# A change to a kernel

A Trainium2 kernel in Tile for eight cores. Each change is traced through the code before it is run; then its result is given, and at the end why.

## The inputs

From the reference program:

~~~python
kernel_name = 'mk_decoder_preln_d1_seqx_r4_d85932'
~~~

The reference program's inputs, by name, type and shape, before any split over the cores:

~~~text
x: bfloat16 [4, 512, 256]
ctx_1024: bfloat16 [4, 64, 256]
L0_attn_query_proj: bfloat16 [16, 16, 256]
L0_attn_key_proj: bfloat16 [16, 16, 256]
L0_attn_value_proj: bfloat16 [16, 64, 256]
L0_attn_output_proj: bfloat16 [256, 16, 64]
L0_xattn_fm_w: bfloat16 [16, 16]
L0_xattn_fm_b: bfloat16 [16]
L0_xattn_fc_w: bfloat16 [256, 512]
L0_xattn_fc_b: bfloat16 [256]
L0_ffn_W_r: bfloat16 [256, 256]
L0_ffn_W_k: bfloat16 [256, 256]
L0_ffn_W_v: bfloat16 [256, 256]
L0_ffn_mu_r: bfloat16 [256]
L0_ffn_mu_k: bfloat16 [256]
~~~

## The kernel

This version passes the check below.

~~~python
import ml_dtypes
import numpy as np
import concourse.bass as bass
from concourse import mybir
from concourse.libnrt import (
    PhysicalAddress,
    get_dma_mask_from_physical,
    logical_to_physical_core_id,
)
F = mybir.ActivationFunctionType
A = mybir.AluOpType
X = mybir.AxisListType.X
BF = mybir.dt.bfloat16
F32 = mybir.dt.float32
HF = mybir.dt.float16
POOL = mybir.EngineType.Pool
B_WO, B_FC, B_WV, B_RK, NB = 0, 8, 12, 14, 22
def input_shard_spec():
    ab = ("core_a", "core_b")
    every = ("core_a", "core_b", "hbm")
    return {
        "x": (ab, None, None),
        "ctx_1024": (ab, None, None),
        "L0_attn_query_proj": (None, "hbm", None),
        "L0_attn_key_proj": ("hbm", None, None),
        "L0_attn_value_proj": ("hbm", None, None),
        "L0_attn_output_proj": (every, None, None),
        "L0_xattn_fc_w": (every, None),
        "L0_ffn_W_r": (every, None),
        "L0_ffn_W_k": (every, None),
        "L0_ffn_W_v": (every, None),
    }
def _peer(arm, rank):
    lg = arm.logical - arm.logical % 8 + rank
    phys = logical_to_physical_core_id(lg % 128, arm.node_id_4, trn_type="TRN2")
    return PhysicalAddress.from_phys(phys), get_dma_mask_from_physical(arm.pa.phys, phys)
def _consts():
    c = np.zeros((128, 128 + 128 + 8 + 4 + 1), np.float32)
    i = np.arange(128)
    c[i, i] = 1.0
    c[:, 128:256] = i[:, None] // 16 == i[None, :] // 16
    c[:, 256:264] = i[:, None] // 16 == np.arange(8)[None, :]
    c[:, 264:268] = ((i[:, None] // 16) % 4 == np.arange(4)[None, :]) / 16.0
    c[:, 268] = np.where(i < 64, 1.0, -1.0)
    sel = np.zeros((128, 512), np.float32)
    for h in range(8):
        sel[h, 64 * h : 64 * h + 64] = -1.0
    return c.astype(ml_dtypes.bfloat16), sel.astype(ml_dtypes.bfloat16), np.eye(128, dtype=np.float16)
def kernel(tc, ins, outs):
    nc = tc.nc
    out = outs[0]
    cst_np, sel_np, idh_np = _consts()
    cst_d = nc.inline_tensor(cst_np, name="cst_tab")
    sel_d = nc.inline_tensor(sel_np, name="sel_tab")
    idh_d = nc.inline_tensor(idh_np, name="idh_tab")
    ALL = [list(range(8))]
    with (
        tc.sbuf_pool(name="w", bufs=1) as wp,
        tc.sbuf_pool(name="wk", bufs=2) as kp,
        tc.psum_pool(name="px", bufs=1) as px,
        tc.manual_schedule(),
    ):
        def T(shape, dt, name):
            return wp.tile(shape, dt, name=name)
        xn = T([128, 4, 256], BF, "xn")
        cst = T([128, 269], BF, "cst")
        idh_t = T([128, 128], HF, "idh")
        sel = T([128, 512], BF, "sel")
        wqk = T([128, 2, 256], BF, "wqk")
        wv = T([128, 4, 256], BF, "wv")
        wn = T([32, NB * 128], HF, "wn")
        wrk = T([32, 2, 256], HF, "wrk")
        mub = T([32, 2, 256], HF, "mub")
        fmw = T([16, 16], BF, "fmw")
        fmb_c = T([16, 1], BF, "fmb_c")
        fmb_r = T([1, 16], BF, "fmb_r")
        fcb = T([128, 256], BF, "fcb")
        one0 = T([128, 128], BF, "one0")
        mxT = T([128, 4, 128], BF, "mxT")
        mxp = T([128, 4, 128], BF, "mxp")
        ctx2 = T([128, 256], BF, "ctx2")
        xw = T([128, 2, 256], BF, "xw")
        g = T([128, 8, 2, 256], BF, "g")
        win = [T([128, 2, 256], HF, f"win{i}") for i in range(4)]
        all_w = T([128, 8, NB * 32], HF, "all_w")
        mine = T([128, NB * 32], HF, "mine")
        hrecv = T([128, 2], HF, "hrecv")
        hsend = T([128, 2], HF, "hsend")
        eps = T([128, 1], F32, "eps")
        ones = T([1, 128], BF, "ones")
        dum = T([128, 1], F32, "dum")
        zer = T([128, 512], BF, "zer")
        nc.vector.memset(fcb[:].bitcast(F32), 0.0)
        xr = ins["x"][0].rearrange("(t p) d -> p t d", p=128)
        nc.sync.dma_start(out=xn[:, 0:2, :], in_=xr[:, 0:2, :])
        nc.scalar.dma_start(out=xn[:, 2:4, :], in_=xr[:, 2:4, :])
        nc.sync.dma_start(out=cst[:], in_=cst_d[:, :])
        nc.scalar.dma_start(out=wqk[:, 1, :], in_=ins["L0_attn_key_proj"].rearrange("h k d -> (h k) d"))
        nc.sync.dma_start(out=wqk[:, 0, :], in_=ins["L0_attn_query_proj"].rearrange("k h d -> h k d"))
        nc.sync.dma_start(out=idh_t[:], in_=idh_d[:, :])
        nc.sync.dma_start(
            out=wv[:],
            in_=ins["L0_attn_value_proj"].rearrange("h v d -> (h v) d").rearrange("(t p) d -> p t d", p=128),
        )
        nc.gpsimd.dma_start(out=wn[:, 0:1024], in_=ins["L0_attn_output_proj"].rearrange("d h v -> d (h v)"))
        nc.gpsimd.dma_start(out=wn[:, 1024:1536], in_=ins["L0_xattn_fc_w"][:, :])
        nc.gpsimd.dma_start(out=wrk[:, 0, :], in_=ins["L0_ffn_W_r"][:, :])
        nc.gpsimd.dma_start(out=wrk[:, 1, :], in_=ins["L0_ffn_W_k"][:, :])
        nc.gpsimd.dma_start(
            out=mub[:, 0, :], in_=ins["L0_ffn_mu_r"].rearrange("(o p) -> o p", o=1).broadcast_to([32, 256])
        )
        nc.gpsimd.dma_start(
            out=mub[:, 1, :], in_=ins["L0_ffn_mu_k"].rearrange("(o p) -> o p", o=1).broadcast_to([32, 256])
        )
        nc.gpsimd.dma_start(out=wn[:, 1536:1792], in_=ins["L0_ffn_W_v"][:, :])
        nc.sync.dma_start(out=ctx2[0:64, :], in_=ins["ctx_1024"][0])
        nc.sync.dma_start(out=ctx2[64:128, :], in_=ins["ctx_1024"][0])
        nc.sync.dma_start(out=fmw[:], in_=ins["L0_xattn_fm_w"][:, :])
        nc.sync.dma_start(out=fmb_c[:], in_=ins["L0_xattn_fm_b"].rearrange("(p o) -> p o", o=1))
        nc.sync.dma_start(out=fmb_r[:], in_=ins["L0_xattn_fm_b"].rearrange("(o p) -> o p", o=1))
        nc.sync.dma_start(out=fcb[0:1, :], in_=ins["L0_xattn_fc_b"].rearrange("(o p) -> o p", o=1))
        nc.sync.dma_start(out=sel[:], in_=sel_d[:, :])
        pid = nc.sync.partition_id()
        half = pid & 1
        nc.sync.dma_start(out=xw[:], in_=ins["x"][0, bass.ds(half * 256, 256), :].rearrange("(t p) d -> p t d", p=128))
        ident = cst[:, 0:128]
        idh = idh_t[:]
        bmask = cst[:, 128:256]
        mk4 = cst[:, 264:268]
        nc.vector.memset(zer[:].bitcast(F32), 0.0)
        nc.vector.memset(eps[:], 1e-5)
        neg1 = T([128, 4], F32, "neg1")
        nc.vector.memset(neg1[:], -1.0)
        nc.scalar.activation(dum[:], eps[:], F.Abs_reciprocal_sqrt)
        nc.vector.memset(hrecv[:], 0.0)
        nc.vector.memset(ones[:], 1.0)
        vs = T([128, 8, 4, 2, 64], HF, "vs")
        for hi in range(2):
            nc.vector.memset(vs[:, hi::2, :, 1 - hi, :].bitcast(F32), 0.0)
        VB = T([128, 8, 2, 33], BF, "VB")
        cc_cm = tc.collective(
            replica_groups=ALL,
            shared_outs=[g[:], hrecv[:], all_w[:]] + [w_[:] for w_ in win],
            sems=8,
        )
        cc = cc_cm.__enter__()
        ps_cm = tc.psum_pool(name="ps", bufs=1)
        pp = ps_cm.__enter__()
        def S(shape=(128, 2, 512), dt=F32, name="s"):
            return pp.tile(list(shape), dt, name=name, tag="s", bufs=3)
        def O(shape=(128, 512), dt=F32, name="o"):
            return px.tile(list(shape), dt, name=name, tag="o", bufs=1)
        def PX(shape=(128, 512), dt=F32, name="o"):
            return px.tile(list(shape), dt, name=name, tag="x", bufs=1)
        def warm(n, dst, cols=512):
            for _ in range(n):
                nc.tensor.matmul(dst, zer[:, 0:128], zer[:, 0:cols])
        wt = PX(name="wt")
        warm(7, wt[:])
        mv = T([128, 4, 2], F32, "mv")
        rs = T([128, 4], F32, "rs")
        xh = T([128, 4, 256], HF, "xh")
        bn = T([128, 4, 6], F32, "bn")
        wqkT = T([128, 2, 2, 128], HF, "wqkT")
        wvT = T([128, 2, 512], HF, "wvT")
        xT = T([128, 2, 512], HF, "xT")
        def stats(t):
            nc.vector.bn_stats(bn[:, t, :], xn[:, t, :])
        def aggr(t):
            nc.vector.bn_aggr(mv[:, t, :], bn[:, t, :])
            nc.scalar.activation(rs[:, t : t + 1], mv[:, t, 1:2], F.Abs_reciprocal_sqrt, bias=eps[:])
        tpx = [S((128, 2, 256), HF, f"tpx{i}") for i in range(2)]
        def apply(t):
            nc.vector.tensor_scalar(
                xh[:, t, :], xn[:, t, :], mv[:, t, 0:1], rs[:, t : t + 1], op0=A.subtract, op1=A.mult
            )
        def tr_h(t):
            for b in range(2):
                nc.tensor.transpose(
                    tpx[t // 2][:, b, 128 * (t % 2) : 128 * (t % 2) + 128], xh[:, t, 128 * b : 128 * b + 128], idh
                )
        tpw = O((128, 2, 2, 128), BF, "tpw")
        for i in (1, 0):
            for b in range(2):
                nc.tensor.transpose(tpw[:, i, b, :], wqk[:, i, 128 * b : 128 * b + 128], ident)
        stats(0)
        stats(1)
        aggr(0)
        stats(2)
        aggr(1)
        stats(3)
        apply(0)
        tr_h(0)
        warm(1, wt[:])
        aggr(2)
        apply(1)
        tr_h(1)
        aggr(3)
        nc.scalar.copy(wqkT[:], tpw[:])
        nc.scalar.activation(dum[:], rs[:, 3:4], F.Exp, scale=-1.0)
        apply(2)
        tr_h(2)
        apply(3)
        def hmask(h, n=512):
            return cst[:, 256 + h : 257 + h].broadcast_to([128, n])
        qT = T([128, 512], HF, "qT")
        kT = T([128, 512], HF, "kT")
        kM = [T([128, 512], HF, f"kM{i}") for i in range(8)]
        pk_ = [O((128, 256), F32, "pk0"), S((128, 256), F32, "pk1")]
        pq_ = [PX((128, 256), F32, "pq0"), S((128, 256), F32, "pq1")]
        tpv = S((128, 2, 512), BF, "tpv")
        def proj(i, dst, hf):
            for b in range(2):
                nc.tensor.matmul(
                    dst, wqkT[:, i, b, :], xT[:, b, 256 * hf : 256 * hf + 256], start=b == 0, stop=b == 1
                )
        tr_h(3)
        warm(1, wt[:])
        nc.vector.tensor_copy(xT[:, :, 0:256], tpx[0][:])
        nc.vector.tensor_copy(xT[:, :, 256:512], tpx[1][:])
        proj(1, pk_[0][:], 0)
        proj(0, pq_[0][:], 0)
        proj(0, pq_[1][:], 1)
        proj(1, pk_[1][:], 1)
        for b in range(2):
            for r in range(4):
                nc.tensor.transpose(tpv[:, b, 128 * r : 128 * r + 128], wv[:, r, 128 * b : 128 * b + 128], ident)
        nc.vector.tensor_tensor(kM[0][:, 0:256], pk_[0][:], hmask(0, 256), op=A.mult)
        nc.vector.tensor_scalar(qT[:, 0:256], pq_[0][:], 0.25, None, op0=A.mult)
        nc.scalar.activation(qT[:, 256:512], pq_[1][:], F.Copy, scale=0.25)
        nc.vector.tensor_tensor(kM[0][:, 256:512], pk_[1][:], hmask(0, 256), op=A.mult)
        nc.vector.tensor_copy(wvT[:, 0, :], tpv[:, 0, :])
        for i in range(2):
            nc.scalar.copy(kT[:, 256 * i : 256 * i + 256], pk_[i][:])
        nc.scalar.copy(wvT[:, 1, :], tpv[:, 1, :])
        def emit_kM(h, parts=1):
            n = 512 // parts
            for i in range(parts):
                nc.gpsimd.tensor_tensor(kM[h][:, n * i : n * i + n], kT[:, n * i : n * i + n], hmask(h, n), op=A.mult)
        vN = T([128, 4, 8, 64], HF, "vN")
        def emit_v(t):
            vv = (PX if t % 2 else O)(name="vv")
            if t < 2:
                warm(2, vv[:])
            for b in range(2):
                nc.tensor.matmul(
                    vv[:], xT[:, b, 128 * t : 128 * t + 128], wvT[:, b, :], start=b == 0, stop=b == 1
                )
            dst = vN[:, t].rearrange("p h v -> p (h v)")
            (nc.vector.tensor_copy if t < 2 else nc.scalar.copy)(dst, vv[:])
        def wsl(blk):
            return all_w[:, :, 32 * blk : 32 * blk + 32]
        WK = T([128, 2, 2, 256], HF, "WK")
        def emit_w_fold():
            wab = wn[:, B_RK * 128 :].rearrange("p (a i c) -> p a i c", a=2, i=2)
            nc.gpsimd.tensor_tensor(wab[:, 0], wrk[:], mub[:], op=A.mult)
            nc.gpsimd.tensor_tensor(wab[:, 1], wrk[:], wab[:, 0], op=A.subtract)
            wvb = wn[:, B_WV * 128 : B_RK * 128]
            nc.gpsimd.tensor_scalar(wvb, wvb, 0.5, None, op0=A.mult)
        tws = {}
        def emit_w_pack0():
            tws["w"] = PX((128, NB, 32), HF, "tw")
            for j in range(NB):
                nc.tensor.transpose(tws["w"][:, j, :], wn[:, 128 * j : 128 * j + 128], idh[0:32, 0:32])
        def emit_w_pack1():
            nc.vector.tensor_copy(mine[:], tws["w"][:].rearrange("p a b -> p (a b)"))
            cc.remote_dma_broadcast_einops(all_w[:], mine[:], remote_sem=cc.sems[7], repeat="R p f -> S p R f")
        def emit_w_land():
            cc.wait_inc(cc.sems[7], 16, acquire=[all_w[:]])
            for ab in range(2):
                for c in range(2):
                    nc.gpsimd.tensor_copy(
                        WK[:, ab, c, :].rearrange("p (r j) -> p r j", r=8), wsl(B_RK + 4 * ab + 2 + c)
                    )
        B2 = T([128, 2, 2, 64], HF, "B2")
        bcol = T([128, 1], F32, "bcol")
        sgn = T([128, 1], F32, "sgn")
        KB = T([128, 4, 4, 64], BF, "KB")
        ctxT = T([128, 2, 128], HF, "ctxT")
        KT = T([128, 4, 64], BF, "KT")
        R16 = T([16, 8, 16], BF, "R16")
        FM = T([16, 8, 16], BF, "FM")
        br = T([128, 16, 16], BF, "br")
        def emit_ctx0():
            nc.gpsimd.tensor_copy(sgn[:], cst[:, 268:269])
            nc.gpsimd.tensor_copy(R16[:], ident[0:16, 0:16].unsqueeze(1).broadcast_to([16, 8, 16]))
            nc.gpsimd.tensor_copy(FM[:], fmw[:].unsqueeze(1).broadcast_to([16, 8, 16]))
            nc.gpsimd.tensor_copy(br[0:1], fmb_r[:].unsqueeze(1).broadcast_to([1, 16, 16]))
        def emit_ctx_t0():
            tws["c"] = PX((128, 2, 128), BF, "tw")
            for b in range(2):
                nc.tensor.transpose(tws["c"][:, b, :], ctx2[:, 128 * b : 128 * b + 128], ident)
        def emit_ctx_t1():
            nc.vector.tensor_copy(ctxT[:], tws["c"][:])
        def emit_ctx_b0():
            pc = tws["b"] = PX((128, 256), F32, "pc")
            r16 = R16[:].rearrange("p a b -> p (a b)")
            nc.tensor.matmul(pc[:, 0:128], FM[:].rearrange("p a b -> p (a b)"), r16)
            nc.tensor.matmul(pc[:, 128:129], r16, fmb_c[:])
        def emit_ctx_b1():
            pc = tws["b"]
            for s in range(2):
                nc.vector.scalar_tensor_tensor(
                    B2[:, :, s, :], pc[:, 0:128].rearrange("p (g e) -> p g e", g=2), 1.0 - 2 * s,
                    bmask.rearrange("p (g e) -> p g e", g=2), op0=A.mult, op1=A.mult,
                )
            nc.vector.tensor_tensor(bcol[:], pc[:, 128:129], sgn[:], op=A.mult)
        zs = T([128, 512], F32, "zs")
        def emit_ctx_z0():
            zc = tws["z"] = PX((128, 512), F32, "zc")
            for gq in range(4):
                nc.tensor.matmul(
                    zc[:, 256 + 64 * gq : 320 + 64 * gq], B2[:, gq % 2].rearrange("p s e -> p (s e)"),
                    ctxT[:, gq // 2, 0:64],
                )
            for b in range(2):
                zb = zc[:, 128 * b : 128 * b + 128]
                nc.tensor.matmul(zb, one0[:], br[:].rearrange("p a b -> p (a b)")[:, 0:128], start=True, stop=False)
                nc.tensor.matmul(
                    zb.rearrange("p (g e) -> p g e", g=2), ctxT[:, b, :], B2[:, :, 0, :], start=False, stop=True
                )
        def emit_ctx_z1():
            nc.vector.tensor_copy(zs[:], tws["z"][:])
        def emit_ctx_z2():
            zc = zs[:]
            nc.scalar.activation(KT[:].rearrange("p g k -> p (g k)"), zc[:, 256:512], F.Exp, bias=bcol[:])
            zv = zc[:, 0:256].rearrange("p (i h e) -> p i h e", i=8, h=2)
            for h in range(2):
                rows = slice(64 * h, 64 * h + 64)
                nc.scalar.activation(VB[rows, :, h, 0:16], zv[rows, :, h, :], F.Exp)
                nc.scalar.activation(VB[rows, :, h, 16:32], zv[rows, :, h, :], F.Exp, scale=-1.0)
        def emit_kb(gq):
            nc.gpsimd.tensor_tensor(
                KB[:, gq],
                KT[:, gq, :].unsqueeze(1).broadcast_to([128, 4, 64]),
                mk4.unsqueeze(2).broadcast_to([128, 4, 64]),
                op=A.mult,
            )
        sums = T([128, 8, 4], F32, "sums")
        rec = T([128, 8, 4], F32, "rec")
        nmx = T([128, 8, 4], F32, "nmx")
        E = [kp.tile([128, 4, 512], HF, name=f"E{i}", tag=f"E{i}", bufs=1) for i in range(3)]
        sc = {}
        def emit_S(gi):
            h, m2 = gi // 2, gi % 2
            if gi == 0:
                sc[gi] = [PX(name="sc")[:], O(name="sc")[:]]
            else:
                t = S(name="sc")
                sc[gi] = [t[:, 0, :], t[:, 1, :]]
                sc[gi, "t"] = t
            for j in range(2):
                m = 2 * m2 + j
                nc.tensor.matmul(sc[gi][j], kM[h][:, 128 * m : 128 * m + 128], qT[:])
        def emit_max(gi):
            h, m2 = gi // 2, gi % 2
            if gi == 0:
                for j in range(2):
                    nc.vector.tensor_reduce(nmx[:, h, j : j + 1], sc[gi][j], op=A.max, axis=X, negate=True)
            else:
                nc.vector.tensor_reduce(
                    nmx[:, h, 2 * m2 : 2 * m2 + 2], sc[gi, "t"][:], op=A.max, axis=X, negate=True
                )
        def emit_exp(gi):
            h, m2 = gi // 2, gi % 2
            for j in range(2):
                m = 2 * m2 + j
                nc.scalar.activation(
                    E[h % 3][:, m, :], sc[gi][j], F.Exp, bias=nmx[:, h, m : m + 1],
                    accum_out=sums[:, h, m : m + 1],
                )
        def emit_vs(h, eng, ms=slice(0, 4)):
            n = ms.stop - ms.start
            if h in (4, 5):
                nc.gpsimd.tensor_tensor(rec[:, h, ms], sums[:, h, ms], neg1[:], op=A.pow)
            else:
                nc.vector.reciprocal(rec[:, h, ms], sums[:, h, ms])
            eng.tensor_tensor(
                vs[:, h, ms, h % 2, :], vN[:, ms, h, :], rec[:, h, ms].unsqueeze(2).broadcast_to([128, n, 64]),
                op=A.mult,
            )
        po = [None]
        def emit_AV(h, ms=(0, 1, 2, 3), halves=(0, 1)):
            hi = h % 2
            if h < 6:
                if hi == 0 and ms[0] == 0:
                    po[0] = O(name="po")
                parts = [(po[0][:], slice(0, 512))]
            else:
                parts = []
                for i in halves:
                    if hi == 0 and ms[0] == 0:
                        po[0] = po[0] if i else {}
                        po[0][i] = S((128, 256), F32, "po")
                    parts.append((po[0][i][:], slice(256 * i, 256 * i + 256)))
            for m in ms:
                for p, sl in parts:
                    nc.tensor.matmul(
                        p, vs[:, h, m].rearrange("p a v -> p (a v)"), E[h % 3][:, m, sl],
                        start=hi == 0 and m == 0, stop=hi == 1 and m == 3,
                    )
        oTs = {}
        def emit_send(i):
            oT = kp.tile([128, 512], HF, name="oT")
            if i == 1:
                nc.scalar.copy(oT[:], po[0][:])
            elif i < 3:
                nc.vector.tensor_copy(oT[:], po[0][:])
            else:
                nc.vector.tensor_copy(oT[:, 0:256], po[0][0][:])
                nc.scalar.copy(oT[:, 256:512], po[0][1][:])
            oTs[i] = oT
        def emit_trig(i):
            oT = oTs[i]
            for arm in tc.SwitchCoreId([POOL]):
                me = arm.logical % 8
                q = me % 2
                pa, mask = _peer(arm, me ^ 1)
                assert mask == 0xFFFF
                cc.remote_dma_fused(
                    [
                        bass.RemoteDMATransfer(
                            dma_engine_mask=mk,
                            src=oT[:, 256 * hf : 256 * hf + 256],
                            dst=bass.Dst(win[i][:, q, :], rid=to.rid, pnc=to.pnc, write_sem=cc.sems[i].sem),
                        )
                        for mk, hf, to in ((0x00FF, 1 - q, pa), (0xFF00, q, arm.pa))
                    ]
                )
        def emit_recv(i):
            cc.wait_inc(cc.sems[i], 16, acquire=[win[i][:]])
        nc.gpsimd.memset(mxT[:], 0.0)
        nc.gpsimd.memset(mxp[:], 0.0)
        nc.gpsimd.memset(br[:], 0.0)
        nc.gpsimd.memset(one0[:], 0.0)
        nc.gpsimd.memset(one0[0:1, :], 1.0)
        nc.gpsimd.memset(VB[:], 0.0)
        nc.gpsimd.memset(VB[0:64, :, 0, 32:33], 1.0)
        nc.gpsimd.memset(VB[64:128, :, 1, 32:33], 1.0)
        emit_kM(1, 2)
        emit_kM(2)
        emit_w_fold()
        emit_kM(3)
        emit_S(0)
        emit_max(0)
        emit_S(1)
        emit_max(1)
        x1 = {}
        def emit_x1(t, pieces):
            if t not in x1:
                x1[t] = (PX if t == 1 else O)((128, 256), F32, f"x1{t}")
                nc.tensor.matmul(x1[t][:], ident, xw[:, t, :], start=True, stop=False, skip_group_check=True)
            for i in pieces:
                for q in range(2):
                    nc.tensor.matmul(
                        x1[t][:].rearrange("p (r j) -> p r j", r=8),
                        win[i][:, q, 128 * t : 128 * t + 128], wsl(B_WO + 4 * q + i),
                        start=False, stop=(i == 3 and q == 1), skip_group_check=True,
                    )
        for gi in range(16):
            h = gi // 2
            if gi + 2 < 16:
                emit_S(gi + 2)
            if gi == 4:
                emit_w_pack0()
                emit_AV(0)
            elif gi % 2 == 0 and gi > 5:
                emit_AV(h - 2, (2, 3))
            if gi == 13:
                emit_vs(6, nc.vector, slice(0, 2))
            elif gi == 14:
                emit_vs(6, nc.vector, slice(2, 4))
                emit_send(2)
                emit_trig(2)
            elif gi == 15:
                emit_vs(7, nc.vector, slice(0, 2))
            elif gi % 2 == 0 and h > 1:
                emit_vs(h - 1, nc.gpsimd)
                if 4 <= h + 3 < 8:
                    emit_kM(h + 3)
            emit_exp(gi)
            if gi == 3:
                emit_v(2)
                emit_v(3)
                emit_vs(0, nc.gpsimd)
                emit_kM(4)
            if gi + 2 < 16:
                emit_max(gi + 2)
            if gi == 1:
                emit_v(0)
                emit_v(1)
            if gi in (6, 10):
                emit_send((gi - 6) // 4)
            if gi in (8, 10):
                emit_trig((gi - 8) // 2)
            if gi == 4:
                emit_w_pack1()
            if gi % 2 == 1 and 1 < h < 7:
                emit_AV(h - 1, (0, 1))
            if gi == 5:
                emit_ctx0()
                emit_ctx_t0()
            elif gi == 6:
                emit_ctx_t1()
            elif gi == 8:
                emit_ctx_b0()
            elif gi == 9:
                emit_ctx_b1()
            elif gi == 10:
                emit_ctx_z0()
            elif gi == 11:
                emit_ctx_z1()
            elif gi == 12:
                emit_w_land()
                emit_recv(0)
            elif gi == 13:
                emit_recv(1)
            elif gi == 14:
                emit_AV(6, (0, 1), (0,))
                emit_x1(1, (0, 1))
            elif gi == 15:
                emit_AV(6, (0, 1), (1,))
                emit_AV(6, (2, 3))
                emit_AV(7, (0, 1))
                emit_recv(2)
        emit_ctx_z2()
        emit_kb(0)
        emit_kb(1)
        emit_vs(7, nc.vector, slice(2, 4))
        emit_AV(7, (2, 3))
        emit_send(3)
        emit_trig(3)
        emit_kb(2)
        emit_kb(3)
        ps_cm.__exit__(None, None, None)
        pq_cm = tc.psum_pool(name="pq", bufs=1)
        pq = pq_cm.__enter__()
        def BG(shape, dt, name):
            return pq.tile(list(shape), dt, name=name, tag="b", bufs=4)
        def O2(shape, dt, name):
            return pq.tile(list(shape), dt, name=name, tag="o2", bufs=2)
        emit_x1(1, (2,))
        emit_x1(0, (0, 1, 2))
        nc.scalar.activation(dum[:], sums[:, 7, 3:4], F.Abs_reciprocal_sqrt)
        emit_recv(3)
        emit_x1(1, (3,))
        emit_x1(0, (3,))
        TT = (1, 0)
        mv_ = {t: T([128, 2], F32, f"mvp{t}") for t in TT}
        rs_ = {t: T([128, 1], F32, f"rsp{t}") for t in TT}
        bn_ = {t: T([128, 6], F32, f"bnp{t}") for t in TT}
        xq = {t: T([128, 256], HF, f"xq{t}") for t in TT}
        def bn_st(t):
            nc.vector.bn_stats(bn_[t][:], x1[t][:])
            nc.vector.bn_aggr(mv_[t][:], bn_[t][:])
        def ln_ars(t):
            nc.scalar.activation(rs_[t][:], mv_[t][:, 1:2], F.Abs_reciprocal_sqrt, bias=eps[:])
        def ln_stats(t):
            bn_st(t)
            ln_ars(t)
        def ln_apply(t):
            nc.vector.tensor_scalar(xq[t][:], x1[t][:], mv_[t][:, 0:1], rs_[t][:], op0=A.subtract, op1=A.mult)
        def tr_x(t):
            tq = O2((128, 2, 128), HF, "tq")
            for b in range(2):
                nc.tensor.transpose(tq[:, b, :], xq[t][:, 128 * b : 128 * b + 128], idh)
            return tq
        def fill(n):
            w_ = O2((128, 512), F32, "wt2")
            warm(n, w_[:])
        qTt, oTt = {}, {}
        UN = [(t, b) for t in TT for b in range(2)]
        wt2 = BG((128, 512), F32, "wt2")
        warm(5, wt2[:])
        for t in TT:
            ln_stats(t)
        for t in TT:
            ln_apply(t)
        nc.scalar.activation(dum[:], rs_[0][:], F.Exp, scale=-1.0)
        sn = {u_: BG((128, 2, 256), F32, "sn") for u_ in UN}
        def fs(n):
            warm(n, sn[0, 1][:, 0, :], 256)
        for t in TT:
            tq = tr_x(t)
            if t == 1:
                fs(1)
            qTt[t] = kp.tile([128, 2, 128], HF, name="qTt")
            nc.vector.tensor_copy(qTt[t][:], tq[:])
        Q = {t: kp.tile([128, 4, 128], BF, name="Q") for t in TT}
        ET = {t: kp.tile([128, 8, 128], BF, name="ET") for t in TT}
        ob = {t: kp.tile([128, 2, 8, 32], BF, name="ob") for t in TT}
        st, u = {}, {}
        def emit_Q(t, b):
            zq = O2((128, 2, 128), F32, "zq")
            for g2 in range(2):
                nc.tensor.matmul(zq[:, g2, :], B2[:, g2].rearrange("p s e -> p (s e)"), qTt[t][:, b, :])
            nc.scalar.activation(Q[t][:, 2 * b : 2 * b + 2, :], zq[:], F.Exp, bias=bcol[:])
        def emit_sn(t, b):
            for g2 in range(2):
                gq = 2 * b + g2
                nc.tensor.matmul(sn[t, b][:, g2, :], Q[t][:, gq, :], KB[:, gq].rearrange("p h k -> p (h k)"))
            nc.vector.tensor_reduce(
                mxp[:, UN.index((t, b)), 0:8], sn[t, b][:].rearrange("p g (h k) -> p (g h) k", k=64), op=A.max, axis=X
            )
        def emit_tm(t, b, eng):
            tm = O2((128, 128), BF, "tm")
            nc.tensor.transpose(tm[:], mxp[:, UN.index((t, b)), :], ident)
            eng(mxT[0:8, UN.index((t, b)), :], tm[0:8, :])
        def emit_st_kb(t, b):
            st[t, b] = BG((128, 4, 128), F32, "st")
            for j in range(4):
                i = 4 * b + j
                c = 128 * (i % 2)
                nc.tensor.matmul(
                    st[t, b][:, j, :], KB[:, i // 2].rearrange("p h k -> p (h k)")[:, c : c + 128],
                    Q[t][:, i // 2, :], start=j == 0, stop=False, skip_group_check=True,
                )
        def emit_st_sel(t, b):
            for j in range(4):
                nc.tensor.matmul(
                    st[t, b][:, j, :], sel[:, 128 * j : 128 * j + 128], mxT[:, UN.index((t, b)), :], start=False, stop=True,
                    skip_group_check=True,
                )
            nc.scalar.activation(ET[t][:, 4 * b : 4 * b + 4, :], st[t, b][:], F.Exp)
        def fz(n, i=0):
            warm(n, ff[TT[i]][i][:], 256)
        def emit_u(t, b):
            u[t, b] = BG((128, 4, 66), F32, "u")
            for j in range(4):
                i = 4 * b + j
                nc.tensor.matmul(
                    u[t, b][:, j, :], ET[t][:, i, :], VB[:, i].rearrange("p h f -> p (h f)"),
                    start=True, stop=True, skip_group_check=True,
                )
        def emit_ob(t, b):
            ru = kp.tile([128, 8], F32, name="ru")
            uv = u[t, b][:].rearrange("p j (h f) -> p (j h) f", f=33)
            nc.vector.reciprocal(ru[:], uv[:, :, 32])
            nc.vector.tensor_tensor(
                ob[t][:, b], uv[:, :, 0:32], ru[:].unsqueeze(2).broadcast_to([128, 8, 32]), op=A.mult
            )
        def emit_to(t, b, eng):
            obf = ob[t][:].rearrange("p b h f -> p (b h f)")
            if b == 0:
                oTt[t] = kp.tile([128, 4, 128], BF, name="oTt")
            to = O2((128, 2, 128), BF, "to")
            for c in range(2):
                nc.tensor.transpose(to[:, c, :], obf[:, 256 * b + 128 * c : 256 * b + 128 * c + 128], ident)
            eng(oTt[t][:, 2 * b : 2 * b + 2, :], to[:])
        def emit_fc(t, b):
            for c in (2 * b, 2 * b + 1):
                nc.tensor.matmul(
                    x1[t][:].rearrange("p (r j) -> p r j", r=8), oTt[t][:, c, :], wsl(B_FC + c),
                    start=False, stop=c == 3, skip_group_check=True,
                )
        ff = {}
        act, dve = nc.scalar.copy, nc.vector.tensor_copy
        emit_Q(1, 0)
        emit_Q(1, 1)
        emit_sn(1, 0)
        emit_Q(0, 0)
        emit_sn(1, 1)
        emit_Q(0, 1)
        emit_sn(0, 0)
        emit_tm(1, 0, act)
        emit_st_kb(1, 0)
        emit_sn(0, 1)
        emit_tm(1, 1, act)
        emit_st_sel(1, 0)
        emit_st_kb(1, 1)
        emit_st_sel(1, 1)
        emit_tm(0, 0, dve)
        emit_st_kb(0, 0)
        emit_u(1, 0)
        emit_tm(0, 1, dve)
        emit_ob(1, 0)
        emit_st_sel(0, 0)
        emit_st_kb(0, 1)
        emit_u(1, 1)
        emit_ob(1, 1)
        emit_st_sel(0, 1)
        nc.scalar.activation(dum[:], ET[0][:, 7, 0:1], F.Abs_reciprocal_sqrt, bias=eps[:])
        emit_to(1, 0, dve)
        emit_u(0, 0)
        nc.tensor.matmul(x1[1][:], one0[:], fcb[:], start=False, stop=False, skip_group_check=True)
        nc.tensor.matmul(x1[0][:], one0[:], fcb[:], start=False, stop=False, skip_group_check=True)
        emit_ob(0, 0)
        emit_to(1, 1, dve)
        emit_fc(1, 0)
        emit_u(0, 1)
        ff[1] = [BG((128, 256), F32, "ff") for _ in range(2)]
        emit_ob(0, 1)
        emit_to(0, 0, act)
        emit_fc(1, 1)
        fz(1)
        bn_st(1)
        emit_to(0, 1, act)
        ln_ars(1)
        emit_fc(0, 0)
        emit_fc(0, 1)
        fz(1)
        xp = T([128, 2, 257], HF, "xp")
        y = T([128, 2, 256], BF, "y")
        kr_, th_ = {}, {}
        def emit_xp(t):
            tq = tr_x(t)
            if t == 1:
                nc.vector.tensor_copy(hsend[:], tq[:, :, 127])
            nc.vector.tensor_copy(xp[:, :, 1 + 128 * t : 129 + 128 * t], tq[:])
            if t == 1:
                for arm in tc.SwitchCoreId([POOL]):
                    me = arm.logical % 8
                    if me % 2 == 0:
                        pa, mask = _peer(arm, me ^ 1)
                        cc.remote_dma(
                            hrecv[:], hsend[:], remote_sem=cc.sems[4], pid=pa.pnc, routing_id=pa.rid,
                            dma_engine_mask=mask,
                        )
                    else:
                        cc.wait_inc(cc.sems[4], 16, acquire=[hrecv[:]])
        def emit_shift(t, ab, parts=(0, 1)):
            sl = slice(1 - ab + 128 * t, 129 - ab + 128 * t)
            if 0 in parts:
                for c in range(2):
                    for d in range(2):
                        nc.tensor.matmul(
                            ff[t][0][:, 128 * d : 128 * d + 128], WK[:, ab, c, 128 * d : 128 * d + 128],
                            xp[:, c, sl], start=ab + c + d == 0, stop=ab == 1 and c == 1, skip_group_check=True,
                        )
            if 1 in parts:
                for c in range(2):
                    nc.tensor.matmul(
                        ff[t][1][:].rearrange("p (r j) -> p r j", r=8), xp[:, c, sl],
                        wsl(B_RK + 4 * ab + c), start=ab + c == 0, stop=ab + c == 2,
                    )
        def emit_ka(t):
            kr_[t] = kp.tile([128, 256], F32, name="kr")
            nc.scalar.activation(kr_[t][:], ff[t][0][:], F.Relu)
            ka = kp.tile([128, 2, 128], BF, name="ka")
            nc.scalar.activation(ka[:].rearrange("p d n -> p (d n)"), kr_[t][:], F.Square)
            kr_[t] = ka
        def emit_th(t):
            th_[t] = kp.tile([128, 256], F32, name="th")
            nc.scalar.activation(th_[t][:], ff[t][1][:], F.Tanh, scale=0.5)
        def emit_out(t):
            kv = O2((128, 256), F32, "kv")
            for d in range(2):
                nc.tensor.matmul(
                    kv[:].rearrange("p (r j) -> p r j", r=8), kr_[t][:, d, :], wsl(B_WV + d),
                    start=d == 0, stop=d == 1,
                )
            tmp = kp.tile([128, 256], F32, name="tmp")
            nc.vector.scalar_tensor_tensor(tmp[:], th_[t][:], 1.0, kv[:], op0=A.add, op1=A.mult)
            nc.vector.tensor_tensor(y[:, t, :], tmp[:], x1[t][:], op=A.add)
            for arm in tc.SwitchCoreId([POOL]):
                me = arm.logical % 8
                pa, mask = _peer(arm, 0)
                cc.remote_dma(
                    g[:, me, t, :], y[:, t, :], remote_sem=cc.sems[5 + t], pid=pa.pnc, routing_id=pa.rid,
                    dma_engine_mask=mask,
                )
        ln_apply(1)
        bn_st(0)
        ln_ars(0)
        emit_xp(1)
        ff[0] = [BG((128, 256), F32, "ff") for _ in range(2)]
        nc.scalar.activation(dum[:], rs_[0][:], F.Tanh)
        ln_apply(0)
        fz(2, 1)
        emit_shift(1, 0)
        emit_xp(0)
        fz(2, 1)
        emit_shift(1, 1)
        emit_ka(1)
        emit_th(1)
        emit_shift(0, 0)
        nc.vector.tensor_copy(xp[:, :, 0], hrecv[:])
        emit_shift(0, 1, (0,))
        emit_out(1)
        emit_ka(0)
        emit_shift(0, 1, (1,))
        emit_th(0)
        emit_out(0)
        for t in TT:
            for arm in tc.SwitchCoreId([POOL, mybir.EngineType.SP]):
                me = arm.logical % 8
                if me == 0:
                    tot = 0
                    for r in range(8):
                        src, _ = _peer(arm, r)
                        tot += bin(get_dma_mask_from_physical(src.phys, arm.pa.phys)).count("1")
                    cc.wait_inc(cc.sems[5 + t], tot, acquire=[g[:, :, t, :]])
                    nc.sync.dma_start(
                        out=out.rearrange("b (h t p) d -> p (b h) t d", h=2, p=128)[:, :, t, :], in_=g[:, :, t, :]
                    )
        pq_cm.__exit__(None, None, None)
        cc_cm.__exit__(None, None, None)
~~~

## The check

Each version is built for the chip and then run in the instruction-level simulator with its race detector on. The run must end, and the outputs must be finite and agree with the reference within bounds. A version can fail by a data race, a semaphore race, a deadlock, NaN or inf, wrong values, a read of memory that it has not written, or a refusal by the build. The simulator fills memory that was never written with NaN and refuses most reads of bytes that still belong to an earlier tile. Tile gives a tile its slot at its first write; tiles of one tag take their slots in the order in which the code first writes them, while other ready work may be reordered; a deadlock over slots is found when the kernel is built. The race detector takes semaphore waits and drains, with what follows from them, as order. Queue order serves between TensorE's matmuls and transposes, except in the row-tile case below; on another engine it does not order a compute instruction's write after an earlier compute instruction's read, whatever the distance. It also counts as data races, when nothing orders them, two engines on one PSUM bank and 32-partition quadrant, reads included; two matmuls from different row tiles of one tiling mode into one bank and quadrant; and two Pool instructions in which different Q7 cores both read or both write the same 16 partitions, the cores being counted from each operand's start partition. A wait on an engine's compute instruction covers its earlier compute instructions. Most reads of SBUF or PSUM bytes last written under another tensor's name are refused, padding included.

## Change 1, to the kernel above

~~~diff
--- before.py
+++ after.py
@@ -354,9 +354,9 @@
                 nc.tensor.matmul(sc[gi][j], kM[h][:, 128 * m : 128 * m + 128], qT[:])
         def emit_max(gi):
             h, m2 = gi // 2, gi % 2
-            if gi == 0:
+            if gi < 2:
                 for j in range(2):
-                    nc.vector.tensor_reduce(nmx[:, h, j : j + 1], sc[gi][j], op=A.max, axis=X, negate=True)
+                    nc.vector.tensor_reduce(nmx[:, h, 2 * gi + j : 2 * gi + j + 1], sc[gi][j], op=A.max, axis=X, negate=True)
             else:
                 nc.vector.tensor_reduce(
                     nmx[:, h, 2 * m2 : 2 * m2 + 2], sc[gi, "t"][:], op=A.max, axis=X, negate=True
@@ -550,9 +550,13 @@
         rs_ = {t: T([128, 1], F32, f"rsp{t}") for t in TT}
         bn_ = {t: T([128, 6], F32, f"bnp{t}") for t in TT}
         xq = {t: T([128, 256], HF, f"xq{t}") for t in TT}
+        def bn_raw(t):
+            nc.vector.bn_stats(bn_[t][:], x1[t][:])
+        def bn_ag(t):
+            nc.vector.bn_aggr(mv_[t][:], bn_[t][:])
         def bn_st(t):
-            nc.vector.bn_stats(bn_[t][:], x1[t][:])
-            nc.vector.bn_aggr(mv_[t][:], bn_[t][:])
+            bn_raw(t)
+            bn_ag(t)
         def ln_ars(t):
             nc.scalar.activation(rs_[t][:], mv_[t][:, 1:2], F.Abs_reciprocal_sqrt, bias=eps[:])
         def ln_stats(t):
@@ -572,10 +576,13 @@
         UN = [(t, b) for t in TT for b in range(2)]
         wt2 = BG((128, 512), F32, "wt2")
         warm(5, wt2[:])
-        for t in TT:
-            ln_stats(t)
-        for t in TT:
-            ln_apply(t)
+        bn_st(1)
+        ln_ars(1)
+        bn_raw(0)
+        ln_apply(1)
+        bn_ag(0)
+        ln_ars(0)
+        ln_apply(0)
         nc.scalar.activation(dum[:], rs_[0][:], F.Exp, scale=-1.0)
         sn = {u_: BG((128, 2, 256), F32, "sn") for u_ in UN}
         def fs(n):
@@ -605,6 +612,8 @@
         def emit_tm(t, b, eng):
             tm = O2((128, 128), BF, "tm")
             nc.tensor.transpose(tm[:], mxp[:, UN.index((t, b)), :], ident)
+            if eng is None:
+                return tm
             eng(mxT[0:8, UN.index((t, b)), :], tm[0:8, :])
         def emit_st_kb(t, b):
             st[t, b] = BG((128, 4, 128), F32, "st")
@@ -632,12 +641,15 @@
                     u[t, b][:, j, :], ET[t][:, i, :], VB[:, i].rearrange("p h f -> p (h f)"),
                     start=True, stop=True, skip_group_check=True,
                 )
-        def emit_ob(t, b):
-            ru = kp.tile([128, 8], F32, name="ru")
-            uv = u[t, b][:].rearrange("p j (h f) -> p (j h) f", f=33)
-            nc.vector.reciprocal(ru[:], uv[:, :, 32])
+        ru = {}
+        def uv(t, b):
+            return u[t, b][:].rearrange("p j (h f) -> p (j h) f", f=33)
+        def emit_rec(t, b):
+            ru[t, b] = kp.tile([128, 8], F32, name="ru")
+            nc.vector.reciprocal(ru[t, b][:], uv(t, b)[:, :, 32])
+        def emit_mul(t, b):
             nc.vector.tensor_tensor(
-                ob[t][:, b], uv[:, :, 0:32], ru[:].unsqueeze(2).broadcast_to([128, 8, 32]), op=A.mult
+                ob[t][:, b], uv(t, b)[:, :, 0:32], ru[t, b][:].unsqueeze(2).broadcast_to([128, 8, 32]), op=A.mult
             )
         def emit_to(t, b, eng):
             obf = ob[t][:].rearrange("p b h f -> p (b h f)")
@@ -646,6 +658,10 @@
             to = O2((128, 2, 128), BF, "to")
             for c in range(2):
                 nc.tensor.transpose(to[:, c, :], obf[:, 256 * b + 128 * c : 256 * b + 128 * c + 128], ident)
+            if eng is None:
+                return to
+            put_to(t, b, to, eng)
+        def put_to(t, b, to, eng):
             eng(oTt[t][:, 2 * b : 2 * b + 2, :], to[:])
         def emit_fc(t, b):
             for c in (2 * b, 2 * b + 1):
@@ -672,26 +688,33 @@
         emit_tm(0, 0, dve)
         emit_st_kb(0, 0)
         emit_u(1, 0)
-        emit_tm(0, 1, dve)
-        emit_ob(1, 0)
+        tm_ = emit_tm(0, 1, None)
+        emit_rec(1, 0)
+        dve(mxT[0:8, 3, :], tm_[0:8, :])
+        emit_mul(1, 0)
         emit_st_sel(0, 0)
         emit_st_kb(0, 1)
         emit_u(1, 1)
-        emit_ob(1, 1)
+        emit_rec(1, 1)
+        emit_mul(1, 1)
         emit_st_sel(0, 1)
         nc.scalar.activation(dum[:], ET[0][:, 7, 0:1], F.Abs_reciprocal_sqrt, bias=eps[:])
-        emit_to(1, 0, dve)
+        to10 = emit_to(1, 0, None)
         emit_u(0, 0)
+        emit_rec(0, 0)
+        put_to(1, 0, to10, dve)
+        emit_mul(0, 0)
         nc.tensor.matmul(x1[1][:], one0[:], fcb[:], start=False, stop=False, skip_group_check=True)
         nc.tensor.matmul(x1[0][:], one0[:], fcb[:], start=False, stop=False, skip_group_check=True)
-        emit_ob(0, 0)
-        emit_to(1, 1, dve)
+        emit_u(0, 1)
+        to11 = emit_to(1, 1, None)
+        emit_rec(0, 1)
+        put_to(1, 1, to11, dve)
+        emit_mul(0, 1)
         emit_fc(1, 0)
-        emit_u(0, 1)
         ff[1] = [BG((128, 256), F32, "ff") for _ in range(2)]
-        emit_ob(0, 1)
+        emit_fc(1, 1)
         emit_to(0, 0, act)
-        emit_fc(1, 1)
         fz(1)
         bn_st(1)
         emit_to(0, 1, act)
@@ -759,8 +782,9 @@
                     g[:, me, t, :], y[:, t, :], remote_sem=cc.sems[5 + t], pid=pa.pnc, routing_id=pa.rid,
                     dma_engine_mask=mask,
                 )
+        bn_raw(0)
         ln_apply(1)
-        bn_st(0)
+        bn_ag(0)
         ln_ars(0)
         emit_xp(1)
         ff[0] = [BG((128, 256), F32, "ff") for _ in range(2)]
~~~

### Trace

1. The hunks in order.
   - `emit_max`: gi 1 now takes two column reduces, writing `nmx` columns `2*gi+j`.
   - `bn_st` is split into `bn_raw` (writes `bn_[t]`) and `bn_ag` (writes `mv_[t]`).
   - The first layer norm over `x1` is reordered into an interleaved DVE sequence.
   - `emit_tm` and `emit_to` may return their "o2" tile uncopied; `put_to` later copies the one from `emit_to`, a direct `dve` call the one from `emit_tm`.
   - `emit_ob` becomes `emit_rec` and `emit_mul`, with `ru` now a dict of kp tiles.
   - The tail is reordered: `u(0,1)` comes earlier, and so does `emit_fc(1,1)`.
   - The second layer norm: `bn_raw(0)` comes before `ln_apply(1)`, `bn_ag(0)` after.

2. `emit_max` indices. For gi=0, h=0, m2=0, j gives columns 0, 1 from `sc[0][j]`. For gi=1, h=0, m2=1, the columns are 2, 3 from `sc[1] = [t[:, 0, :], t[:, 1, :]]`. `emit_exp(1)` reads `nmx[:, 0, m]` with m = 2, 3. From gi=2 on, the old branch uses `sc[gi, "t"]`, which is set for every gi but 0. The old slice for gi=1 was 2:4, so the values are the same.

3. Does splitting the gi=1 reduce let ACT meet DVE in one bank? The exp of j=0 needs only column 2, so it can start while the second reduce runs. The tile is (128, 2, 512) fp32, 4096 bytes, hence two banks, with j=0 in bytes 0–2047 and j=1 in 2048–4095. Likewise the first reduce may run while the j=1 matmul writes the other half. The Trainium skill on PSUM says accesses to different banks run clean; the halves are whole banks. The `nmx` columns are disjoint bytes. Closed by the tile's shape.

4. First layer norm. DVE order: bn_stats(1), bn_aggr(1), bn_stats(0), apply(1), bn_aggr(0), apply(0). ACT: `ln_ars(1)`, `ln_ars(0)`. `ln_apply(1)` reads `mv_[1]` and `rs_[1]`, both issued earlier. `bn_ag(0)` reads `bn_[0]`, written by `bn_raw(0)` two DVE instructions before. `ln_apply(0)` follows `ln_ars(0)`. All buffers are separate per t, and these are Tile tiles, so the read-after-write waits are generated from the accesses. No wait was hand-written here and none is removed.

5. `emit_tm(0, 1, None)`: the copy goes to `mxT[0:8, 3, :]`. UN is [(1,0),(1,1),(0,0),(0,1)], so (0,1) is index 3. `emit_st_sel(0,1)` reads that index and comes later. The tm tile holds one of two "o2" slots; the next "o2" tile is `to10`, which takes the slot of tm(0,0), already copied by `dve`. `to11` takes tm_'s slot, whose copy precedes `emit_mul(1, 0)`. Nothing waits on a later copy.

6. Does DVE order make a cycle around tm_? DVE: rec(1,0) waits for u(1,0); then the tm_ copy; then mul(1,0). PE issues u(1,0) before the tm_ transpose and issues `emit_st_sel(0, 0)` after both. u(1,0) needs `ET[1]` blocks 0–3, from `emit_st_sel(1,0)` far earlier. No arrow points backwards.

7. Tag "b", four slots, in first-write order: wt2, sn01 (through `fs`), sn10, sn11, sn00, st10, st11, st00, u10, st01, u11, u00, u01, ff1[0], ff0[1], ff1[1], ff0[0].
   - u00 needs one of st00, u10, st01, u11 gone; st00 ends with the exp into `ET[0]` blocks 0–3, issued before.
   - u01 needs one of u10, st01, u11, u00 gone: `emit_mul(1, 0)`, which ends u10, is earlier in the code.
   - ff1[0], written by `fz(1)`, needs st01's exp, also earlier.
   - ff0[1] needs mul(1,1), then ff1[1] mul(0,0), then ff0[0] mul(0,1), all before these writes.
   Moving u01 ahead of `to11` and of fc(1,0) leaves the order within this tag unchanged.

8. Tag "o2" in the tail: to10, to11, to00, to01. to10's copy is `put_to(1, 0, to10, dve)`, before to11 is written; to11's is `put_to(1, 1, to11, dve)`, before to00. to00 reuses to10's slot and to01 to11's. `fill`, which also uses this tag, is never called.

9. Could PE and DVE deadlock in the tail? PE: to10, u00, the two bias matmuls, u01, to11, fc(1,0), fc(1,1), to00. DVE: mul(1,1), rec(0,0), copy to10, mul(0,0), rec(0,1), copy to11, mul(0,1). rec(0,0) needs u00; u01 needs mul(1,0) and `ET[0]` 4–7; rec(0,1) needs u01; copy to11 needs the to11 transposes, which need mul(1,1); fc(1,1) needs copy to11; to00 needs mul(0,0). Every dependency points at an earlier line.

10. Data moved ahead of its producer? `emit_fc(1, 0)` reads `oTt[1]` chunks 0, 1, written by put_to(1,0); `emit_fc(1, 1)` reads 2, 3 from put_to(1,1). `oTt[1]` is made in `emit_to(1,0)` at b=0, before the early return. `put_to` is a closure defined before any call. `bn_st(1)` still follows fc(1,1), whose c=3 carries stop. The fcb matmuls still precede both fc groups and accumulate with `start=False`.

11. `ru` has name "ru" in kp, bufs 2: ru10, ru11, ru00, ru01. rec(0,0) needs ru10 free, after mul(1,0); rec(0,1) needs ru11, after mul(1,1). Both multiplies are earlier. The multiply has one PSUM tensor (`uv`) and one SBUF tensor (`ru`), within the skill's limit of one PSUM tensor input for VectorE. `ob[t][:, b]` columns are the same as before. No name `uv` or `ru` clashes with the dict `u`.

12. Second layer norm: `bn_raw(0)` reads `x1[0]` after fc(0,0) and fc(0,1), which are issued before it. It rewrites `bn_[0]`, last read by the first `bn_ag(0)`; `bn_ag(0)` rewrites `mv_[0]`, last read by the first `ln_apply(0)`. Those write-after-read pairs are on tracked tiles. `x1[0]` and `x1[1]` lie in tags "o" and "x", different banks, so ACT and PE work for t=1 does not share the bank that bn_raw(0) reads.

13. No semaphore, remote transfer or `wait_inc` is touched, and the eight PSUM banks (2 in px, 4 + 2 in pq) keep their count. The riskiest new access is the gi=1 exp of j=0 beside the second reduce; `t[:, 0, :]` and `t[:, 1, :]` being whole banks closes it. Next is u01's earlier slot claim, closed by `emit_mul(1, 0)` preceding it. The forecast is a pass with unchanged values.

Verdict before the run: it passes the check (chance of passing: 91 in 100).

### Result

The version passed the check.

## Why change 1 passed

A near version read memory that it had not written, or went out of bounds:

~~~text
concourse.bass_interp.WorkerFailure: Worker process crashed during simulation: 1 (exit code 1), 2 (exit code 1), 3 (exit code 1), 4 (exit code 1), 5 (exit code 1), 6 (exit code 1), 7 (exit code 1), 8 (exit code 1)
Worker 1 raised RuntimeError: Attempt to read data for sbuf tensor nmx_283 (id: 71) accessed memory that's uninitialized
(The other workers' errors are in this exception's `raised`, and on stderr.)
~~~

From that version to this one:

~~~diff
--- before.py
+++ after.py
@@ -357,5 +357,5 @@
             if gi < 2:
                 for j in range(2):
-                    nc.vector.tensor_reduce(nmx[:, h, j : j + 1], sc[gi][j], op=A.max, axis=X, negate=True)
+                    nc.vector.tensor_reduce(nmx[:, h, 2 * gi + j : 2 * gi + j + 1], sc[gi][j], op=A.max, axis=X, negate=True)
             else:
                 nc.vector.tensor_reduce(
~~~

The place most easily broken is the column index in `emit_max`. Once gi 1 takes the two-reduce branch, h is 0 for both gi 0 and gi 1, so the index must tell them apart by gi. The line `nmx[:, h, 2 * gi + j : 2 * gi + j + 1]` does so: gi 0 writes columns 0 and 1, gi 1 writes columns 2 and 3. `emit_exp(1)` has m2 = 1 and reads `bias=nmx[:, h, m : m + 1]` with m = 2 and 3, which are therefore written.

The near version differs in this one line. With `j : j + 1` under `if gi < 2`, gi 1 writes columns 0 and 1 a second time, and no instruction writes columns 2 and 3 of h = 0. Its message names `nmx_283` and uninitialized memory; it names no instruction, but in the code only `emit_exp(1)` reads those columns. In the kernel before the change, gi 1 took the `else` branch, whose slice `2 * m2 : 2 * m2 + 2` is 2:4, so `j : j + 1` was right for gi 0 alone.

The rule comes from the check: a version can fail by a read of memory that it has not written.

On a chip. No chip run of this version is shown, and a pass in the simulator leaves that open.

The trace in hindsight. Step 2 decided it: it computed columns 0, 1 and 2, 3 and matched them with the reads of `emit_exp(1)`. Step 5 holds too: "`to11` takes tm_'s slot, whose copy precedes `emit_mul(1, 0)`" is right, and "Nothing waits on a later copy" holds because the copies out of tm(0,0) and tm_ are issued before `to10` and `to11` are written. Recounted: the gi 1 tile is 2 × 512 × 4 = 4096 bytes, two banks; the tag "b" list has 4 + 1 + 4 + 4 + 4 = 17 tiles, as in step 7. The pass settles that the slots of "b" and "o2" make no deadlock and that, in the simulator, the split reduce of step 3 raises no race.

To carry over. When a branch written for one loop index is widened to a second, recompute every index in its body for the new trip and match the written columns with those the later instruction reads.
